# A change to a kernel

A Trainium2 kernel in raw Bass. Each change is traced through the code before it is run; then its result is given, and at the end why.

## The inputs

From the reference program:

~~~python
kernel_name = 'mk_conv_preact_d2_conv_nchw32_b2112d'
_drawn_inputs = setup_inputs
def setup_inputs(seed: int = 0):
    np.random.seed(seed)
    _w = jnp.asarray
    def _rec_inputs():
        import jax
        import jax.numpy as jnp
        _gk = jax.random.key(seed)
        x = -4.117e-05 + 1 * jax.random.normal(jax.random.fold_in(_gk, 1), (8, 32, 512, 512), jnp.float32)
        return x
    x = _rec_inputs()
    def _L0_conv_setup():
        import jax, jax.numpy as jnp
        import numpy as np
        KSIZE = 5
        SIGMA = 1.0
        def _gauss_kernel1d(k: int, sigma: float) -> jnp.ndarray:
            half = (k - 1) * 0.5
            xs = np.linspace(-half, half, k)
            pdf = np.exp(-0.5 * (xs / sigma) ** 2)
            return jnp.asarray(pdf / pdf.sum(), dtype=jnp.float32)
        key = jax.random.key(seed)
        x = jax.random.normal(key, (16, 32, 512, 512), dtype=jnp.float32)
        return {'x': x}
    _L0_conv_all = _L0_conv_setup()
    _L0_conv_in = {k: v for k, v in _L0_conv_all.items() if k in ()}
    del _L0_conv_all
    def _L1_conv_setup():
        import jax, jax.numpy as jnp
        import numpy as np
        NUM_BITS = 8
        QMIN = -2.0 ** (NUM_BITS - 1) + 1.0
        QMAX = 2.0 ** (NUM_BITS - 1) - 1.0
        RUN_MIN, RUN_MAX = (-1.0, 1.0)
        KERNEL, STRIDE, PAD = (3, 1, 1)
        _scale_in = max(max(abs(RUN_MAX), abs(RUN_MIN)) / QMAX, 1e-08)
        INPUT_SCALE = float(2.0 ** np.round(np.log2(_scale_in)))
        def _ste_quant(x, scale):
            xs = x / scale
            return xs + jax.lax.stop_gradient(jnp.round(jnp.clip(xs, QMIN, QMAX)) - xs)
        def _weight_scale(w):
            s = jnp.maximum(jnp.maximum(jnp.abs(jnp.max(w)), jnp.abs(jnp.min(w))) / QMAX, 1e-08)
            return 2.0 ** jnp.round(jnp.log2(s))
        def _adder2d(qx, qw):
            N = qx.shape[0]
            Cout = qw.shape[0]
            patches = jax.lax.conv_general_dilated_patches(qx, (KERNEL, KERNEL), (STRIDE, STRIDE), [(PAD, PAD), (PAD, PAD)])
            _, K, Ho, Wo = patches.shape
            pr = patches.reshape(N, K, Ho * Wo)
            wf = qw.reshape(Cout, K)
            def per_out(wk):
                return -jnp.sum(jnp.abs(pr - wk[None, :, None]), axis=1)
            out = jax.lax.map(jax.checkpoint(per_out), wf)
            return jnp.transpose(out, (1, 0, 2)).reshape(N, Cout, Ho, Wo)
        key = jax.random.key(seed)
        kx, kw = jax.random.split(key)
        x = jax.random.normal(kx, (16, 32, 128, 128), dtype=jnp.float32)
        weight = jax.random.normal(kw, (32, 32, 3, 3), dtype=jnp.float32)
        return {'x': x, 'weight': weight}
    _L1_conv_all = _L1_conv_setup()
    _L1_conv_in = {k: v for k, v in _L1_conv_all.items() if k in ('weight', )}
    del _L1_conv_all
    return {
        "x": x,
        "L1_conv_weight": _L1_conv_in["weight"],
    }
def setup_inputs(seed=0):
    import zlib
    import numpy as np
    out = dict(_drawn_inputs(seed))
    spreads = {}
    factors = {'L1_conv_weight': 2.744}
    for name, (base, spread) in spreads.items():
        noise = np.random.default_rng([zlib.crc32(name.encode()), seed]).standard_normal(out[name].shape)
        drawn = base * np.exp(spread * noise) if base else spread * noise
        out[name] = jnp.asarray(drawn.astype(out[name].dtype))
    for name, factor in factors.items():
        out[name] = (out[name] * factor).astype(out[name].dtype)
    return out
~~~

## The kernel

This version passes the check below. Parts that the changes do not touch are left out, as marked.

~~~python
import concourse.bass as bass
from concourse import mybir
from contextlib import ExitStack
import numpy as np
F32 = mybir.dt.float32
BF16 = mybir.dt.bfloat16
I32 = mybir.dt.int32
I16 = mybir.dt.int16
ALU = mybir.AluOpType
ACT = mybir.ActivationFunctionType
AX = mybir.AxisListType.X
P = 128
N_IMG, C, H, W = 8, 32, 512, 512
BANDS = 4
GROUP_C = 2
TILES = GROUP_C * BANDS
N_GROUPS = N_IMG * C // GROUP_C
XP = W + 4
QP = W + 2
GROUP_N = TILES * W
ROWS = 16
CHUNKS = P // ROWS
N_CHUNKS = N_IMG * CHUNKS
FU = 4
UNITS = C // FU
TAPS = 9
PER_UNIT = FU * TAPS
HALF = UNITS * PER_UNIT // 2
FEAT = ROWS * QP
XT = (ROWS + 2) * QP
QUAD = 4
SETS = 2
RPB = ROWS // QUAD // SETS
UNIT_COLS = RPB * W
MAKERS = (
    "DDDADDDADDDDADDDDADDDADDDADDDADDDDAD",
    "DDADDADDDDADDDDADDDADDDADDDADDDADDDA",
    "DDDDADDDADDADDDADDADDDADDDADDDADDDAD",
    "DDADDDADDDDADDDADDDADDDADDDADDDDDADD",
    "ADDDADDDDADDDADDDADDDDADDDADDDADDDDA",
    "DDDADDADDDDADDDADDDDADDDADDDADDDADDD",
    "ADDDADDDADDDADDDADADDDDADDDADDDADDDD",
    "ADDADDDADDDDADDDADDDADDDADDDADDDDDAD",
)
ORDER = "".join(MAKERS)
N_D, N_A = ORDER.count("D"), ORDER.count("A")
D_SLOTS, A_SLOTS = 4, 2
AHEAD = C // GROUP_C + 2
EPS = 1e-5
Q_SCALE = 128.0
QMAX = 127.0
MAGIC = 1.5 * 2.0 ** 23
BLUR_BANKS = 3
S_HI, S_LO = 2 * UNITS, 0
def blur_taps():
    at = np.linspace(-2.0, 2.0, 5)
    pdf = np.exp(-0.5 * at ** 2)
    return (pdf / pdf.sum()).astype(np.float32)
def slot_of(who, slots):
    total = ORDER.count(who)
    table = []
    for n in range(total):
        slot = n % slots
        if n >= slots:
            before = n - slots
        else:
            before = max(m for m in range(total) if m % slots == slot) - total
        table.append((slot, before + 1))
    return table
def shape_constants():
    k = blur_taps().astype(np.float64)
    own = np.zeros((3, P, P))
    for kind in range(3):
        for out in range(P):
            for d in range(-2, 3):
# ... lines 76 to 84 left out
                own[kind, row, out] += k[d + 2]
    blur = np.stack([own * k[s] for s in range(3)]).transpose(2, 0, 1, 3).reshape(P, 9 * P)
    halo = np.zeros((2, 5, 2, P))
    for s in range(5):
        for r in range(2):
            for out in range(P):
                above, below = (r - 2) - out, P + r - out
                if -2 <= above <= 2:
                    halo[0, s, r, out] = k[above + 2] * k[s]
                if -2 <= below <= 2:
                    halo[1, s, r, out] = k[below + 2] * k[s]
    halo_m = np.zeros((P, P))
    halo_m[:20] = halo.reshape(20, P)
    ident = np.eye(P)
    mean = np.full((P, P), 1.0 / P)
    mean_sq = np.full((P, P), 1.0 / P / 1.0)
    sel = np.zeros((BANDS, C, SETS, FU + 1, SETS, FU, BANDS))
    for b in range(BANDS):
        for s in range(SETS):
            for f in range(FU):
                sel[b, :, s, f, s, f, b] = -2.0 / Q_SCALE
            sel[b, :, s, FU, s, :, b] = -1.0 / Q_SCALE
    band_sum = np.zeros((BANDS, C, QUAD, SETS, FU, BANDS))
    for b in range(BANDS):
        band_sum[b, :, :, :, :, b] = 1.0
    pick = np.zeros((QUAD, SETS, FU, BANDS, FU))
    for f in range(FU):
        pick[:, :, f, :, f] = 1.0 / Q_SCALE
    sign = np.zeros((P, UNITS, FU, TAPS))
    for u in range(UNITS):
        for tap in range(TAPS):
# ... lines 116 to 119 left out
SEL_COLS = SETS * (FU + 1) * 32
KEPT_COLS = 9 * P + 4 * P
SETUP_COLS = P + SEL_COLS + FU + C * TAPS
CONST_COLS = KEPT_COLS + SETUP_COLS
def build(nc, x, weight, consts, out):
    taps = blur_taps().astype(np.float64)
    blur_sum = float(taps.sum() ** 2)
    x1_dram = nc.dram_tensor("x1_scratch", (N_IMG, C, H, W), F32, kind="Internal").ap()
    q_dram = nc.dram_tensor("q_scratch", (N_IMG * C, H + 2, QP), BF16, kind="Internal").ap()
# ... lines 129 to 134 left out
    with ctx:
        def sb(name, shape, dt):
            return ctx.enter_context(nc.sbuf_tensor(name, shape, dt))
        def sem(name):
            return ctx.enter_context(nc.semaphore(name))
        xt = sb("xt", [P, 2 * XT], BF16)
        feat_d = sb("feat_d", [P, D_SLOTS, FEAT], BF16)
        feat_a = sb("feat_a", [P, A_SLOTS, FEAT], BF16)
        res = sb("res", [P, 2, UNIT_COLS], F32)
        s_hi = sb("s_hi", [P, UNIT_COLS], BF16)
        s_lo = sb("s_lo", [P, UNIT_COLS], BF16)
        qw = sb("qw", [P, C * TAPS], F32)
        neg_qw = sb("neg_qw", [P, C * TAPS], F32)
        sel = sb("sel", [P, SETS * (FU + 1), 32], BF16)
        ident_bf = sb("ident_bf", [P, P], BF16)
        bias = sb("bias", [P, UNITS], F32)
        xin = sb("xin", [P, 2, TILES, XP], F32)
        halo = sb("halo", [20, BANDS, W], F32)
        q_int = sb("q_int", [P, TILES, XP], I16)
        kept = sb("kept", [P, KEPT_COLS], F32)
        centre = sb("centre", [P, 3, P], F32)
        x_stats = sb("x_stats", [P, 2], F32)
        x1_stats = sb("x1_stats", [P, 2], F32)
        stats6 = sb("stats6", [P, TILES, 6], F32)
        stats6_x1 = sb("stats6_x1", [P, TILES, 6], F32)
        moment = sb("moment", [P, 5], F32)
        neg_half = sb("neg_half", [P, 1], F32)
        spread = sb("spread", [P, 4], F32)
        coef1 = sb("coef1", [P, 2, 3], F32)
        coef2 = sb("coef2", [P, 2], F32)
        small = sb("small", [P, 8], F32)
        q_out = q_int[:, :, :].bitcast(BF16)
        q_rows = q_out[:, :, 1:1 + QP]
        blur_m = kept[:, 0:9 * P].rearrange("p (s k m) -> p s k m", s=3, k=3)
# ... lines 169 to 182 left out
        sums = ctx.enter_context(nc.psum_tensor("sums", [P, 2, UNIT_COLS], F32))
        blurred = ctx.enter_context(nc.psum_tensor("blurred", [P, BLUR_BANKS, W], F32))
        scal = ctx.enter_context(nc.psum_tensor("scal", [P, W], F32))
# ... lines 186 to 191 left out
        x_loaded, reflected, halo_loaded = sem("x_loaded"), sem("reflected"), sem("halo_loaded")
        x_seen, x1_seen, act_step = sem("x_seen"), sem("x1_seen"), sem("act_step")
        sum1, sum2, copied1, copied2 = sem("sum1"), sem("sum2"), sem("copied1"), sem("copied2")
        spread1, spread2, coefs1_ready, coefs2_ready = sem("spread1"), sem("spread2"), sem("coefs1_ready"), sem("coefs2_ready")
        pool_step, centre_ready = sem("pool_step"), sem("centre_ready")
        tile_blurred, x1_ready, x1_stored = sem("tile_blurred"), sem("x1_ready"), sem("x1_stored")
        q_int_ready, q_ready, q_stored = sem("q_int_ready"), sem("q_ready"), sem("q_stored")
        kept_loaded, setup_loaded, w_loaded = sem("kept_loaded"), sem("setup_loaded"), sem("w_loaded")
        border_clear, border_stored = sem("border_clear"), sem("border_stored")
        passed = sem("passed")
        setup_v, setup_t, neg_ready = sem("setup_v"), sem("setup_t"), sem("neg_ready")
        block = ctx.enter_context(nc.Block())
        FINISH_AT = 1
        EVICT_AT = 6
        S_STEPS = (106, 110, 114, 118, 122, 126, 130, 134, 138)
        S_HI_STEP = 8
        S_TAKE_STEP = 10
        S_LO_STEP = 13
        MEAN_STEPS = (90, 98, 113, 121)
        COPY_STEPS = (96, 103, 119, 126)
        CENTRE_STEP = 133
        BLUR_STEPS = (1, 3, 5, 7, 9, 11, 13, 15, 17, 19, 21, 23, 25, 27, 29, 31, 34, 36, 38, 40, 42, 44, 46, 48, 50, 52, 54, 56, 58, 60,
            62, 64, 67, 69, 71, 73, 75, 77, 79, 81, 83, 85, 87, 89, 91, 93, 95, 98)
        X1_STEPS = (17, 29, 42, 55, 67, 80, 93, 106)
        QUANTISE_STEP = 136
        CLIP_STEP = 141
        FIRST_MEANS = (26, 30, 4, 7)
        X_STATS_STEPS = (78, 81, 84, 87)
        X1_STATS_STEPS = (40, 64, 88, 109)
        D_TABLE, A_TABLE = slot_of("D", D_SLOTS), slot_of("A", A_SLOTS)
        PREP_CHUNKS = (N_GROUPS - AHEAD) // 2
        def wait_counted(engine, semaphore, count):
            engine.wait_ge(semaphore, count)
            engine.sem_inc(passed, 1)
        @block.sync
        def _(sync):
            def load_x(g, p):
                sync.dma_start(xin[:, p, :, 2:2 + W], x_tiles[:, bass.ds(g * TILES, TILES), :]).then_inc(x_loaded, 16)
            def load_halo(p, ch):
                t = ch * BANDS
                for s in range(5):
                    sync.dma_start(halo[2 * s:2 * s + 2, 1:4, :], xin[P - 2:P, p, t:t + 3, s:s + W]).then_inc(halo_loaded, 16)
                    sync.dma_start(halo[10 + 2 * s:12 + 2 * s, 0:3, :], xin[0:2, p, t + 1:t + 4, s:s + W]).then_inc(halo_loaded, 16)
            def halo_first(g, p, blurred_before):
                wait_counted(sync, reflected, 4 * g + 4)
                if blurred_before is not None:
                    wait_counted(sync, tile_blurred, blurred_before)
                load_halo(p, 0)
            def halo_second(g, p):
                wait_counted(sync, tile_blurred, 8 * g + 4)
                load_halo(p, 1)
            def store_x1(g, p):
                wait_counted(sync, x1_ready, 8 * g + 8)
                sync.dma_start(x1_tiles_v[:, bass.ds(g * TILES, TILES), :], xin[:, p, :, 2:2 + W]).then_inc(x1_stored, 16)
            def next_x(g, p, following):
                wait_counted(sync, q_int_ready, g + 1)
                wait_counted(sync, x1_stored, 16 * g + 16)
                load_x(following, p)
            def store_q(g):
                wait_counted(sync, q_ready, g + 1)
                for ch in range(GROUP_C):
                    sync.dma_start(q_dram[bass.ds(g * GROUP_C + ch, 1), 1:1 + H, :].rearrange("c (b k) w -> k (c b) w", k=P),
                                   q_rows[:, ch * BANDS:(ch + 1) * BANDS, :]).then_inc(q_stored, 16)
            def load_chunk(k):
                img, part, slot = k // CHUNKS, k % CHUNKS, k % 2
                for b in range(BANDS):
                    sync.dma_start(xt[C * b:C * b + C, bass.ds(slot * XT, XT)],
                                   q_flat[bass.ds(img * C, C), bass.ds(part * FEAT + b * P * QP, XT)]).then_inc(xt_loaded, 16)
            def unit_rows(rows, k, u, j, s):
                return rows[bass.ds((k // CHUNKS) * (C * BANDS) + u * (FU * BANDS), FU * BANDS),
                            bass.ds((k % CHUNKS) * (ROWS * W) + (SETS * j + s) * UNIT_COLS, UNIT_COLS)]
            def unit_part(u, j, s):
                at = 32 * j + FU * BANDS * s
                return res[at:at + FU * BANDS, u % 2, :]
            def load_res(k, u):
                for j in range(QUAD):
                    for s in range(SETS):
                        sync.dma_start(unit_part(u, j, s), unit_rows(x1_rows, k, u, j, s)).then_inc(res_loaded[u % 2], 16)
            def store_unit(k, u):
                wait_counted(sync, sums_free, UNITS * k + (u + 3))
                for j in range(QUAD):
                    for s in range(SETS):
                        sync.dma_start(unit_rows(out_rows, k, u, j, s), unit_part(u, j, s)).then_inc(out_stored[u % 2], 16)
                wait_counted(sync, out_stored[u % 2], (UNITS // 2 * k + (u // 2 + 1)) * (16 * QUAD * SETS))
# ... lines 276 to 293 left out
            sync.wait_ge(border_stored, 16 * N_IMG)
            sync.wait_ge(q_stored, 32 * (C // GROUP_C))
            load_chunk(0)
            store_x1(AHEAD - 1, (AHEAD - 1) % 2)
# ... lines 298 to 300 left out
            store_q(AHEAD - 1)
            def iteration(k, half, prep, last):
                g = 2 * k + half + AHEAD
                for v in range(UNITS // 2):
                    u = half * (UNITS // 2) + v
                    if prep and v == 1:
                        halo_second(g, half)
                    if prep and v == 3:
                        halo_first(g + 1, 1 - half, 8 * g + 8)
                        store_x1(g, half)
                        next_x(g, half, (g + 2) % N_GROUPS)
                        store_q(g)
                    store_unit(k, u)
                    if u + 2 < UNITS:
                        load_res(k, u + 2)
                    elif not last:
                        load_res(k + 1, u + 2 - UNITS)
            def chunks(first, end, prep, last):
                with sync.Fori(first, end) as k:
                    if not last:
                        if prep:
                            wait_counted(sync, q_stored, 32 * (2 * k + AHEAD))
                        else:
                            sync.wait_ge(q_stored, 32 * N_GROUPS)
                        wait_counted(sync, xt_loaded, 64 * k + 64)
                        load_chunk(k + 1)
                    for half in range(2):
                        iteration(k, half, prep, last)
            chunks(0, PREP_CHUNKS, True, False)
            chunks(PREP_CHUNKS, N_CHUNKS - 1, False, False)
            chunks(N_CHUNKS - 1, N_CHUNKS, False, True)
            sync.wait_ge(x_loaded, 16 * (N_GROUPS + 2))
            sync.wait_ge(halo_loaded, 320 * N_GROUPS + 160)
        @block.gpsimd
        def _(pool):
            def reflect(g, p):
                wait_counted(pool, x_loaded, 16 * g + 16)
                for dst, src in ((0, 4), (1, 3), (W + 2, W), (W + 3, W - 1)):
                    nc.gpsimd.tensor_copy(xin[:, p, :, dst:dst + 1], xin[:, p, :, src:src + 1]).then_inc(reflected, 1)
            def chain(base, instructions, done):
                for n, make in enumerate(instructions):
                    if n:
                        wait_counted(pool, pool_step, base + n)
                    ins = make()
                    if n < len(instructions) - 1:
                        ins.then_inc(pool_step, 1)
                    else:
                        ins.then_inc(done, 1)
            def two(o, a, b, op):
                return lambda: nc.gpsimd.tensor_tensor(o, a, b, op)
            def spread_of(stats, mean, d, square):
                return [two(d, stats[:, 0:1], mean, ALU.add), two(square, d, d, ALU.mult)]
            spread_x = spread_of(x_stats, moment[:, 0:1], spread[:, 0:1], spread[:, 1:2])
            spread_x1 = spread_of(x1_stats, moment[:, 3:4], spread[:, 2:3], spread[:, 3:4])
            def coefs_x(p):
                scale, shift, std = coef1[:, p, 0:1], coef1[:, p, 1:2], coef1[:, p, 2:3]
                return [two(scale, moment[:, 1:2], neg_half[:, :], ALU.pow), two(shift, moment[:, 2:3], scale, ALU.mult),
                        two(std, moment[:, 1:2], scale, ALU.mult)]
            scale2, shift2 = coef2[:, 0:1], coef2[:, 1:2]
            coefs_x1 = [two(scale2, moment[:, 4:5], neg_half[:, :], ALU.pow), two(shift2, moment[:, 3:4], scale2, ALU.mult)]
            def first_coefs(g, p, at):
                reflect(g, p)
                wait_counted(pool, x_seen, g + 1)
                wait_counted(pool, copied1, 2 * g + 1)
                chain(at, spread_x, spread1)
                wait_counted(pool, copied1, 2 * g + 2)
                chain(at + 1, coefs_x(p), coefs1_ready)
            def second_coefs(g, at):
                wait_counted(pool, x1_seen, g + 1)
                wait_counted(pool, copied2, 2 * g + 1)
                chain(at, spread_x1, spread2)
                wait_counted(pool, copied2, 2 * g + 2)
                chain(at + 1, coefs_x1, coefs2_ready)
            pool.wait_ge(kept_loaded, 16)
# ... lines 375 to 379 left out
                    second_coefs(g, 5 * g + 6)
        @block.scalar
        def _(act):
            junk = q_out[:, :, 2:2 + W]
            def x1_tile(g, p, i):
                if i == 0:
                    act.wait_ge(coefs1_ready, g + 1)
                act.wait_ge(tile_blurred, 8 * g + i + 1)
                nc.scalar.activation(xin[:, p, i, 2:2 + W], blurred[:, (i + 2) % BLUR_BANKS, :], ACT.Identity,
                                     bias=coef1[:, p, 1:2], scale=coef1[:, p, 0:1]).then_inc(x1_ready, 1)
            def quantise(g, p):
                act.wait_ge(coefs2_ready, g + 1)
                if not (isinstance(g, int) and g == 0):
                    act.wait_ge(q_stored, 32 * g)
                nc.scalar.activation(q_int[:, :, 2:2 + W], xin[:, p, :, 2:2 + W], ACT.Identity,
                                     bias=coef2[:, 1:2], scale=coef2[:, 0:1]).then_inc(q_int_ready, 1)
            def evict_unit(unit, u):
                act.wait_ge(unit_done, unit + 1)
                nc.scalar.activation(res[:, u % 2, :], sums[:, u % 2, :], ACT.Identity, bias=bias[:, u:u + 1]).then_inc(sums_free, 1)
            def keep_s_hi(k):
                act.wait_ge(s_summed, k + 1)
                nc.scalar.activation(s_hi[:, :], blurred[:, 0:2, :].rearrange("p a w -> p (a w)"), ACT.Identity, scale=-1.0).then_inc(s_hi_ready, 1)
            def keep_s_lo(k):
                act.wait_ge(s_rest, k + 1)
                nc.scalar.activation(s_lo[:, :], blurred[:, 0:2, :].rearrange("p a w -> p (a w)"), ACT.Identity, scale=-1.0).then_inc(s_lo_ready, 1)
            act.sem_inc(sums_free, 2)
            act.wait_ge(border_stored, 16 * N_IMG)
            for g in range(AHEAD):
                if g:
                    quantise(g - 1, (g - 1) % 2)
                for i in range(3):
                    x1_tile(g, g % 2, i)
                for i in range(3, TILES):
                    x1_tile(g, g % 2, i)
            quantise(AHEAD - 1, (AHEAD - 1) % 2)
            act.wait_ge(neg_ready, 1)
            def prep_step(g, p, step):
                if step in X1_STEPS:
                    x1_tile(g, p, X1_STEPS.index(step))
                if step == QUANTISE_STEP:
                    quantise(g, p)
            def iteration(k, prep):
                source = act.snap((k % 2) * XT)
                made = act.snap(k * N_A)
                a = 0
                for i, who in enumerate(ORDER):
                    u, at = i // PER_UNIT, i % PER_UNIT
                    tap, f = at // FU, at % FU
                    half, step = i // HALF, i % HALF
                    if who == "A":
                        slot, used = A_TABLE[a]
                        wait_counted(act, feat_a_free, made + (used + A_SLOTS))
                        nc.scalar.activation(feat_a[:, slot, :], xt[:, bass.ds(source + (tap // 3) * QP, FEAT)], ACT.Relu,
                                             bias=neg_qw[:, (u * FU + f) * TAPS + tap:(u * FU + f) * TAPS + tap + 1]).then_inc(feat_a_ready, 1)
                        a += 1
                    if at == EVICT_AT:
                        if u:
                            evict_unit(UNITS * k + (u - 1), u - 1)
                        elif prep:
                            with act.If(k):
                                evict_unit(UNITS * k - 1, UNITS - 1)
                        else:
                            evict_unit(UNITS * k - 1, UNITS - 1)
                    if half == 0 and step == S_HI_STEP:
                        keep_s_hi(k)
                    if half == 0 and step == S_LO_STEP:
                        keep_s_lo(k)
                    if prep:
                        prep_step(2 * k + half + AHEAD, half, step)
            def chunks(first, end, prep):
                with act.Fori(first, end) as k:
                    act.wait_ge(xt_loaded, 64 * k + 64)
                    iteration(k, prep)
            chunks(0, PREP_CHUNKS, True)
# ... lines 454 to 456 left out
        def _(dve):
# ... lines 458 to 461 left out
            n = [0]
            def chained(ins):
                n[0] += 1
                ins.then_inc(setup_v, 1)
                dve.wait_ge(setup_v, n[0])
            dve.wait_ge(w_loaded, 16 * BANDS)
            dve.wait_ge(kept_loaded, 16)
            dve.wait_ge(setup_loaded, 16)
            chained(nc.vector.tensor_copy(ident_bf[:, :], ident))
            chained(nc.vector.tensor_copy(sel[:, :, :].rearrange("p f m -> p (f m)"), sel_f32))
# ... lines 472 to 475 left out
            n[0] += 1
            dve.wait_ge(setup_t, 1)
            chained(nc.vector.tensor_reduce(wrow[:, 0:1], scal[0:1, 0:P], AX, ALU.max))
            chained(nc.vector.tensor_scalar(wrow[:, 0:1], wrow[:, 0:1], float(np.float32(1.0 / QMAX)), 1e-8, ALU.mult, ALU.max))
# ... lines 480 to 482 left out
            n[0] += 1
            dve.wait_ge(setup_t, 2)
            chained(nc.vector.tensor_copy(small[:, 3:4], scal[:, P:P + 1]))
            chained(nc.vector.tensor_scalar(qw[:, :], qw[:, :], small[:, 3:4], QMAX, ALU.mult, ALU.min))
            chained(nc.vector.tensor_scalar(qw[:, :], qw[:, :], -QMAX, MAGIC, ALU.max, ALU.add))
            chained(nc.vector.tensor_scalar(qw[:, :], qw[:, :], MAGIC, None, ALU.subtract))
            nc.vector.tensor_scalar(neg_qw[:, :], qw[:, :], -1.0, None, ALU.mult).then_inc(neg_ready, 1)
            chained(nc.vector.tensor_tensor(signed, qw[:, :], sign, ALU.mult))
            nc.vector.tensor_reduce(wsum, signed.rearrange("p (f t) -> p f t", t=TAPS), AX, ALU.add).then_inc(setup_v, 1)
            n[0] += 1
            dve.wait_ge(setup_t, 3)
            chained(nc.vector.tensor_tensor(picked, scal[:, 2 * P:2 * P + C].rearrange("p (a f) -> p a f", f=FU),
                                            pick.rearrange("p (a f) -> p a f", a=1).broadcast_to([P, UNITS, FU]), ALU.mult))
            chained(nc.vector.tensor_reduce(bias[:, :], picked, AX, ALU.add))
            def see_tiles(g, p, part, of, first, last, seen):
                for i in range(first, last):
                    ins = nc.vector.bn_stats(part[:, i, :], xin[:, p, i, 2:2 + W])
                if last == TILES:
                    ins.then_inc(act_step, 1)
                    wait_counted(dve, act_step, 2 * g + 3 if seen is x1_seen else 1 if isinstance(g, int) and g == 0 else 2 * g)
                    nc.vector.bn_aggr(of[:, :], part[:, :, :].rearrange("p t s -> p (t s)")).then_inc(seen, 1)
            def x_tiles_seen(g, p, quarter):
                if quarter == 0:
                    dve.wait_ge(x_loaded, 16 * g + 16)
                see_tiles(g, p, stats6, x_stats, 2 * quarter, 2 * quarter + 2, x_seen)
            def x1_tiles_seen(g, p, quarter):
                dve.wait_ge(x1_ready, 8 * g + 2 * quarter + 2)
                see_tiles(g, p, stats6_x1, x1_stats, 2 * quarter, 2 * quarter + 2, x1_seen)
            def copy_sum(g, n):
                dve.wait_ge(sum1 if n < 2 else sum2, 2 * g + n % 2 + 1)
                if n == 0:
                    nc.vector.tensor_scalar(moment[:, 2:3], scal[:, 0:1], -blur_sum, None, ALU.mult)
                    nc.vector.tensor_scalar(moment[:, 0:1], scal[:, 0:1], -1.0, None, ALU.mult).then_inc(copied1, 1)
                elif n == 1:
                    nc.vector.tensor_scalar(moment[:, 1:2], scal[:, 1:2], EPS, None, ALU.add).then_inc(copied1, 1)
                elif n == 2:
                    nc.vector.tensor_scalar(moment[:, 3:4], scal[:, 2:3], -1.0, None, ALU.mult).then_inc(copied2, 1)
                else:
                    nc.vector.tensor_scalar(moment[:, 4:5], scal[:, 3:4], EPS, Q_SCALE ** -2, ALU.add, ALU.mult).then_inc(copied2, 1)
            def make_centre(g, p):
                dve.wait_ge(coefs1_ready, g + 1)
                if not (isinstance(g, int) and g == 0):
                    dve.wait_ge(tile_blurred, 8 * g)
                nc.vector.scalar_tensor_tensor(out=centre[:, :, :], in0=ident.rearrange("p (a m) -> p a m", a=1).broadcast_to([P, 3, P]),
                                               scalar=coef1[:, p, 2:3], in1=blur_m[:, 2, :, :], op0=ALU.mult, op1=ALU.add).then_inc(centre_ready, 1)
            def clip_q(g):
                dve.wait_ge(q_int_ready, g + 1)
                nc.vector.tensor_scalar(q_out[:, :, 2:2 + W], q_int[:, :, 2:2 + W], -QMAX, QMAX, ALU.max, ALU.min).then_inc(q_ready, 1)
            for quarter in range(4):
                x_tiles_seen(0, 0, quarter)
            copy_sum(0, 0)
            copy_sum(0, 1)
            make_centre(0, 0)
            for g in range(AHEAD):
                if g:
                    x1_tiles_seen(g - 1, (g - 1) % 2, 3)
                    copy_sum(g - 1, 2)
                    copy_sum(g - 1, 3)
                    clip_q(g - 1)
                for quarter in range(2):
                    x1_tiles_seen(g, g % 2, quarter)
                for quarter in range(4):
                    x_tiles_seen(g + 1, (g + 1) % 2, quarter)
                copy_sum(g + 1, 0)
                copy_sum(g + 1, 1)
                x1_tiles_seen(g, g % 2, 2)
                make_centre(g + 1, (g + 1) % 2)
            x1_tiles_seen(AHEAD - 1, (AHEAD - 1) % 2, 3)
            copy_sum(AHEAD - 1, 2)
            copy_sum(AHEAD - 1, 3)
            clip_q(AHEAD - 1)
            def prep_step(g, p, step):
                if step in X_STATS_STEPS:
                    x_tiles_seen(g + 1, 1 - p, X_STATS_STEPS.index(step))
                if step in X1_STATS_STEPS:
                    x1_tiles_seen(g, p, X1_STATS_STEPS.index(step))
                if step in COPY_STEPS:
                    which = COPY_STEPS.index(step)
                    copy_sum(g + 1 if which < 2 else g, which)
                if step == CENTRE_STEP:
                    make_centre(g + 1, 1 - p)
                if step == CLIP_STEP:
                    clip_q(g)
            def iteration(k, prep):
                source = dve.snap((k % 2) * XT)
                made = dve.snap(k * N_D)
                d = 0
                for i, who in enumerate(ORDER):
                    u, at = i // PER_UNIT, i % PER_UNIT
                    tap, f = at // FU, at % FU
                    half, step = i // HALF, i % HALF
                    if who == "D":
                        slot, used = D_TABLE[d]
                        dve.wait_ge(feat_d_free, made + (used + D_SLOTS))
                        nc.vector.tensor_scalar(feat_d[:, slot, :], xt[:, bass.ds(source + (tap // 3) * QP, FEAT)],
                                                qw[:, (u * FU + f) * TAPS + tap:(u * FU + f) * TAPS + tap + 1], None, ALU.max).then_inc(feat_d_ready, 1)
                        d += 1
                    if prep:
                        prep_step(2 * k + half + AHEAD, half, step)
            def chunks(first, end, prep):
                with dve.Fori(first, end) as k:
                    dve.wait_ge(xt_loaded, 64 * k + 64)
                    iteration(k, prep)
            chunks(0, PREP_CHUNKS, True)
            chunks(PREP_CHUNKS, N_CHUNKS, False)
        @block.tensor
        def _(pe):
# ... lines 590 to 592 left out
            pe.wait_ge(setup_v, 6)
            nc.tensor.matmul(scal[0:1, 0:P], small[:, 2:3], ident, start=True, stop=True).then_inc(setup_t, 1)
            pe.wait_ge(setup_v, 11)
            nc.tensor.matmul(scal[:, P:P + 1], ones_row, wrow[:, 2:3], start=True, stop=True).then_inc(setup_t, 1)
            pe.wait_ge(setup_v, 17)
            nc.tensor.matmul(scal[:, 2 * P:2 * P + C], band_sum, wsum, start=True, stop=True).then_inc(setup_t, 1)
            pe.wait_ge(setup_v, 19)
            def group_mean(g, n):
                seen, spread_ready, summed = (x_seen, spread1, sum1) if n < 2 else (x1_seen, spread2, sum2)
                stats = x_stats if n < 2 else x1_stats
                if n % 2 == 0:
                    pe.wait_ge(seen, g + 1)
                    nc.tensor.matmul(scal[:, n:n + 1], mean_m, stats[:, 0:1], start=True, stop=True).then_inc(summed, 1)
                else:
                    pe.wait_ge(spread_ready, g + 1)
                    nc.tensor.matmul(scal[:, n:n + 1], mean_m, spread[:, n:n + 1], start=True, stop=False)
                    nc.tensor.matmul(scal[:, n:n + 1], mean_sq_m, stats[:, 1:2], start=False, stop=True).then_inc(summed, 1)
            def blur_piece(g, p, n, after_s=None):
                i, s = n // 6, n % 6
                band = i % BANDS
                kind = 0 if band == 0 else 2 if band == BANDS - 1 else 1
                dst = blurred[:, (i + 2) % BLUR_BANKS, :]
                if n == 0:
                    pe.wait_ge(centre_ready, g + 1)
                    pe.wait_ge(reflected, 4 * g + 4)
                if s == 0 and i >= BLUR_BANKS:
                    pe.wait_ge(x1_ready, 8 * g + (i - 2))
                elif s == 0 and i < 2 and not (isinstance(g, int) and g == 0):
                    pe.wait_ge(x1_ready, 8 * g + (i - 1))
                if s == 0 and i == 1 and after_s is not None:
                    pe.wait_ge(s_lo_ready, after_s + 1)
# ... lines 624 to 630 left out
            def sum_s(slot, tap, done):
                for s in range(SETS):
                    for r in range(RPB):
                        for j in range(QUAD):
                            at = slot * XT + ((SETS * j + s) * RPB + r + tap // 3) * QP + tap % 3
                            ins = nc.tensor.matmul(blurred[32 * j:32 * j + 32, r, :], sel[:, s * (FU + 1) + FU, :], xt[:, at:at + W],
                                                   start=(tap == 0 and s == 0), stop=(tap == TAPS - 1 and s == SETS - 1))
                if done:
                    ins.then_inc(s_summed, 1)
            def take_s_hi(k):
                pe.wait_ge(s_hi_ready, k + 1)
                for r in range(RPB):
                    ins = nc.tensor.matmul(blurred[:, r, :], ident_bf[:, :], s_hi[:, r * W:(r + 1) * W], start=False, stop=True,
                                           skip_group_check=True)
                ins.then_inc(s_rest, 1)
            for n in range(2):
                group_mean(0, n)
# ... lines 648 to 656 left out
            pe.wait_ge(xt_loaded, 64)
            pe.wait_ge(x1_ready, 8 * AHEAD)
            for tap in range(TAPS):
                sum_s(0, tap, tap == TAPS - 1)
            def sum_feature(u, tap, f, slot, feat, free):
                kw = tap % 3
                for s in range(SETS):
                    for r in range(RPB):
                        for j in range(QUAD):
                            at = ((SETS * j + s) * RPB + r) * QP + kw
                            ins = nc.tensor.matmul(sums[32 * j:32 * j + 32, u % 2, r * W:(r + 1) * W], sel[:, s * (FU + 1) + f, :], feat[:, slot, at:at + W],
                                                   start=(tap == 0 and f == 0 and s == 0), stop=False)
                ins.then_inc(free, 1)
            def finish_unit(unit, k, u):
                pe.wait_ge(s_lo_ready, k + 1)
                pe.wait_ge(res_loaded[u % 2], (UNITS // 2 * k + (u // 2 + 1)) * (16 * QUAD * SETS))
                for r in range(RPB):
                    dst = sums[:, u % 2, r * W:(r + 1) * W]
                    nc.tensor.matmul(dst, ident_bf[:, :], s_hi[:, r * W:(r + 1) * W], start=False, stop=False)
                    nc.tensor.matmul(dst, ident_bf[:, :], s_lo[:, r * W:(r + 1) * W], start=False, stop=False)
                for r in range(RPB):
                    ins = nc.tensor.matmul(sums[:, u % 2, r * W:(r + 1) * W], ident, res[:, u % 2, r * W:(r + 1) * W], start=False, stop=True)
                ins.then_inc(unit_done, 1)
            def prep_step(k, g, p, step):
                if step in BLUR_STEPS:
                    for n, at in enumerate(BLUR_STEPS):
                        if at == step:
                            blur_piece(g, p, n, k if p == 0 else None)
                if step in MEAN_STEPS:
                    which = MEAN_STEPS.index(step)
                    group_mean(g + 1 if which < 2 else g, which)
            def iteration(k, prep, last):
                parity = pe.snap(k % 2)
                d_made, a_made = pe.snap(k * N_D), pe.snap(k * N_A)
                d = a = 0
                for i, who in enumerate(ORDER):
                    u, at = i // PER_UNIT, i % PER_UNIT
                    tap, f = at // FU, at % FU
                    half, step = i // HALF, i % HALF
                    g = 2 * k + half + AHEAD
                    if at == 0:
                        pe.wait_ge(sums_free, UNITS * k + (u + 1))
                    if who == "D":
                        pe.wait_ge(feat_d_ready, d_made + (d + 1))
                        sum_feature(u, tap, f, D_TABLE[d][0], feat_d, feat_d_free)
                        d += 1
                    else:
                        pe.wait_ge(feat_a_ready, a_made + (a + 1))
                        sum_feature(u, tap, f, A_TABLE[a][0], feat_a, feat_a_free)
                        a += 1
                    if at == FINISH_AT:
                        if u:
                            finish_unit(UNITS * k + (u - 1), k, u - 1)
                        elif prep:
                            with pe.If(k):
                                finish_unit(UNITS * k - 1, k - 1, UNITS - 1)
                        else:
                            finish_unit(UNITS * k - 1, k - 1, UNITS - 1)
                    if half == 0 and step == S_TAKE_STEP:
                        take_s_hi(k)
                    if half == 1 and not last and step in S_STEPS:
                        at_tap = S_STEPS.index(step)
                        if at_tap == 0:
                            pe.wait_ge(xt_loaded, 64 * k + 128)
                            pe.wait_ge(x1_ready, 8 * g + 8 if prep else 8 * N_GROUPS)
                        with pe.If(parity):
                            sum_s(0, at_tap, at_tap == TAPS - 1)
                        with pe.If(1 - parity):
                            sum_s(1, at_tap, at_tap == TAPS - 1)
                    if prep:
                        prep_step(k, g, half, step)
            def chunks(first, end, prep, last):
                with pe.Fori(first, end) as k:
                    pe.wait_ge(xt_loaded, 64 * k + 64)
                    iteration(k, prep, last)
# ... lines 732 to 735 left out
def kernel(x, L1_conv_weight):
    import concourse.bacc as bacc
    from concourse.bass_utils import run_bass_kernel_spmd
    nc = bacc.Bacc("TRN2", target_bir_lowering=False, num_devices=1)
    arrays = {"x": np.ascontiguousarray(x), "weight": np.ascontiguousarray(L1_conv_weight), "consts": shape_constants()}
    args = [nc.dram_tensor(n, a.shape, mybir.dt.from_np(a.dtype), kind="ExternalInput").ap() for n, a in arrays.items()]
    out = nc.dram_tensor("out", (N_IMG, C, H, W), F32, kind="ExternalOutput").ap()
    build(nc, *args, out)
    return run_bass_kernel_spmd(nc, [arrays], core_ids=[0]).results[0]["out"]
~~~

## The check

Each version is built for the chip and then run in the instruction-level simulator with its race detector on. The run must end, and the outputs must be finite and agree with the reference within bounds. A version can fail by a data race, a semaphore race, a deadlock, NaN or inf, wrong values, a read of memory that it has not written, or a refusal by the build. The simulator fills memory that was never written with NaN and refuses most reads of bytes that still belong to an earlier tile.

## Change 1, to the kernel above

~~~diff
--- before.py
+++ after.py
@@ -34,13 +34,13 @@
 UNIT_COLS = RPB * W
 MAKERS = (
     "DDDADDDADDDDADDDDADDDADDDADDDADDDDAD",
-    "DDADDADDDDADDDDADDDADDDADDDADDDADDDA",
-    "DDDDADDDADDADDDADDADDDADDDADDDADDDAD",
-    "DDADDDADDDDADDDADDDADDDADDDADDDDDADD",
-    "ADDDADDDDADDDADDDADDDDADDDADDDADDDDA",
-    "DDDADDADDDDADDDADDDDADDDADDDADDDADDD",
-    "ADDDADDDADDDADDDADADDDDADDDADDDADDDD",
-    "ADDADDDADDDDADDDADDDADDDADDDADDDDDAD",
+    "DDADDDADDDDADDDADDDADDDDADDDADDDADDD",
+    "DDADDDDDDADDDADDDADDDADDDDADDDADDDAD",
+    "DDDDADDDDADDDADDDADDDADDDADDDDDADDDA",
+    "DDDADDDADDDDADDDADDDADDDADDDADDDDADD",
+    "DADDDADDDDADDDADDDADDDDADDDADDDADDDD",
+    "DADDDDDDADDDADDDADDDADDDDADDDADDDADD",
+    "DDADDDDDADDDADDDADDDADDDDADDADDDDDAD",
 )
 ORDER = "".join(MAKERS)
 N_D, N_A = ORDER.count("D"), ORDER.count("A")
@@ -97,7 +97,7 @@
     halo_m[:20] = halo.reshape(20, P)
     ident = np.eye(P)
     mean = np.full((P, P), 1.0 / P)
-    mean_sq = np.full((P, P), 1.0 / P / 1.0)
+    mean_sq = np.full((P, P), 1.0 / P / GROUP_N)
     sel = np.zeros((BANDS, C, SETS, FU + 1, SETS, FU, BANDS))
     for b in range(BANDS):
         for s in range(SETS):
@@ -155,8 +155,8 @@
         centre = sb("centre", [P, 3, P], F32)
         x_stats = sb("x_stats", [P, 2], F32)
         x1_stats = sb("x1_stats", [P, 2], F32)
-        stats6 = sb("stats6", [P, TILES, 6], F32)
-        stats6_x1 = sb("stats6_x1", [P, TILES, 6], F32)
+        x1_part = sb("x1_part", [P, TILES], F32)
+        x1_junk = sb("x1_junk", [P, TILES], F32)
         moment = sb("moment", [P, 5], F32)
         neg_half = sb("neg_half", [P, 1], F32)
         spread = sb("spread", [P, 4], F32)
@@ -207,8 +207,8 @@
         S_HI_STEP = 8
         S_TAKE_STEP = 10
         S_LO_STEP = 13
-        MEAN_STEPS = (90, 98, 113, 121)
-        COPY_STEPS = (96, 103, 119, 126)
+        MEAN_STEPS = (79, 86, 114, 121)
+        COPY_STEPS = (85, 91, 119, 126)
         CENTRE_STEP = 133
         BLUR_STEPS = (1, 3, 5, 7, 9, 11, 13, 15, 17, 19, 21, 23, 25, 27, 29, 31, 34, 36, 38, 40, 42, 44, 46, 48, 50, 52, 54, 56, 58, 60,
             62, 64, 67, 69, 71, 73, 75, 77, 79, 81, 83, 85, 87, 89, 91, 93, 95, 98)
@@ -216,8 +216,9 @@
         QUANTISE_STEP = 136
         CLIP_STEP = 141
         FIRST_MEANS = (26, 30, 4, 7)
-        X_STATS_STEPS = (78, 81, 84, 87)
-        X1_STATS_STEPS = (40, 64, 88, 109)
+        X_SUM_STEP = 70
+        X_SQUARE_STEP = 76
+        X1_SQUARE_STEP = 110
         D_TABLE, A_TABLE = slot_of("D", D_SLOTS), slot_of("A", A_SLOTS)
         PREP_CHUNKS = (N_GROUPS - AHEAD) // 2
         def wait_counted(engine, semaphore, count):
@@ -349,7 +350,7 @@
             def two(o, a, b, op):
                 return lambda: nc.gpsimd.tensor_tensor(o, a, b, op)
             def spread_of(stats, mean, d, square):
-                return [two(d, stats[:, 0:1], mean, ALU.add), two(square, d, d, ALU.mult)]
+                return [two(d, stats[:, 0:1], mean, ALU.subtract), two(square, d, d, ALU.mult)]
             spread_x = spread_of(x_stats, moment[:, 0:1], spread[:, 0:1], spread[:, 1:2])
             spread_x1 = spread_of(x1_stats, moment[:, 3:4], spread[:, 2:3], spread[:, 3:4])
             def coefs_x(p):
@@ -386,11 +387,28 @@
                     act.wait_ge(coefs1_ready, g + 1)
                 act.wait_ge(tile_blurred, 8 * g + i + 1)
                 nc.scalar.activation(xin[:, p, i, 2:2 + W], blurred[:, (i + 2) % BLUR_BANKS, :], ACT.Identity,
-                                     bias=coef1[:, p, 1:2], scale=coef1[:, p, 0:1]).then_inc(x1_ready, 1)
+                                     bias=coef1[:, p, 1:2], scale=coef1[:, p, 0:1], accum_out=x1_part[:, i:i + 1]).then_inc(x1_ready, 1)
+            def x_sum(g, p):
+                act.wait_ge(x_loaded, 16 * g + 16)
+                if not (isinstance(g, int) and g < 2):
+                    act.wait_ge(q_stored, 32 * (g - 1))
+                nc.scalar.activation(junk, xin[:, p, :, 2:2 + W], ACT.Identity, scale=-1.0 / GROUP_N,
+                                     accum_out=x_stats[:, 0:1]).then_inc(act_step, 1)
+            def x_square(g, p):
+                act.wait_ge(act_step, 1 if isinstance(g, int) and g == 0 else 2 * g)
+                nc.scalar.activation(junk, xin[:, p, :, 2:2 + W], ACT.Square, bias=x_stats[:, 0:1],
+                                     accum_out=x_stats[:, 1:2]).then_inc(x_seen, 1)
+            def x1_square(g, p):
+                act.wait_ge(x1_ready, 8 * g + 8)
+                nc.scalar.activation(x1_junk[:, :], x1_part[:, :], ACT.Identity, scale=-1.0 / GROUP_N,
+                                     accum_out=x1_stats[:, 0:1]).then_inc(act_step, 1)
+                act.wait_ge(act_step, 2 * g + 3)
+                if not (isinstance(g, int) and g == 0):
+                    act.wait_ge(q_stored, 32 * g)
+                nc.scalar.activation(junk, xin[:, p, :, 2:2 + W], ACT.Square, bias=x1_stats[:, 0:1],
+                                     accum_out=x1_stats[:, 1:2]).then_inc(x1_seen, 1)
             def quantise(g, p):
                 act.wait_ge(coefs2_ready, g + 1)
-                if not (isinstance(g, int) and g == 0):
-                    act.wait_ge(q_stored, 32 * g)
                 nc.scalar.activation(q_int[:, :, 2:2 + W], xin[:, p, :, 2:2 + W], ACT.Identity,
                                      bias=coef2[:, 1:2], scale=coef2[:, 0:1]).then_inc(q_int_ready, 1)
             def evict_unit(unit, u):
@@ -404,18 +422,30 @@
                 nc.scalar.activation(s_lo[:, :], blurred[:, 0:2, :].rearrange("p a w -> p (a w)"), ACT.Identity, scale=-1.0).then_inc(s_lo_ready, 1)
             act.sem_inc(sums_free, 2)
             act.wait_ge(border_stored, 16 * N_IMG)
+            x_sum(0, 0)
+            x_square(0, 0)
             for g in range(AHEAD):
                 if g:
+                    x1_square(g - 1, (g - 1) % 2)
                     quantise(g - 1, (g - 1) % 2)
                 for i in range(3):
                     x1_tile(g, g % 2, i)
+                x_sum(g + 1, (g + 1) % 2)
+                x_square(g + 1, (g + 1) % 2)
                 for i in range(3, TILES):
                     x1_tile(g, g % 2, i)
+            x1_square(AHEAD - 1, (AHEAD - 1) % 2)
             quantise(AHEAD - 1, (AHEAD - 1) % 2)
             act.wait_ge(neg_ready, 1)
             def prep_step(g, p, step):
                 if step in X1_STEPS:
                     x1_tile(g, p, X1_STEPS.index(step))
+                if step == X_SUM_STEP:
+                    x_sum(g + 1, 1 - p)
+                if step == X_SQUARE_STEP:
+                    x_square(g + 1, 1 - p)
+                if step == X1_SQUARE_STEP:
+                    x1_square(g, p)
                 if step == QUANTISE_STEP:
                     quantise(g, p)
             def iteration(k, prep):
@@ -494,29 +524,15 @@
             chained(nc.vector.tensor_tensor(picked, scal[:, 2 * P:2 * P + C].rearrange("p (a f) -> p a f", f=FU),
                                             pick.rearrange("p (a f) -> p a f", a=1).broadcast_to([P, UNITS, FU]), ALU.mult))
             chained(nc.vector.tensor_reduce(bias[:, :], picked, AX, ALU.add))
-            def see_tiles(g, p, part, of, first, last, seen):
-                for i in range(first, last):
-                    ins = nc.vector.bn_stats(part[:, i, :], xin[:, p, i, 2:2 + W])
-                if last == TILES:
-                    ins.then_inc(act_step, 1)
-                    wait_counted(dve, act_step, 2 * g + 3 if seen is x1_seen else 1 if isinstance(g, int) and g == 0 else 2 * g)
-                    nc.vector.bn_aggr(of[:, :], part[:, :, :].rearrange("p t s -> p (t s)")).then_inc(seen, 1)
-            def x_tiles_seen(g, p, quarter):
-                if quarter == 0:
-                    dve.wait_ge(x_loaded, 16 * g + 16)
-                see_tiles(g, p, stats6, x_stats, 2 * quarter, 2 * quarter + 2, x_seen)
-            def x1_tiles_seen(g, p, quarter):
-                dve.wait_ge(x1_ready, 8 * g + 2 * quarter + 2)
-                see_tiles(g, p, stats6_x1, x1_stats, 2 * quarter, 2 * quarter + 2, x1_seen)
             def copy_sum(g, n):
                 dve.wait_ge(sum1 if n < 2 else sum2, 2 * g + n % 2 + 1)
                 if n == 0:
-                    nc.vector.tensor_scalar(moment[:, 2:3], scal[:, 0:1], -blur_sum, None, ALU.mult)
-                    nc.vector.tensor_scalar(moment[:, 0:1], scal[:, 0:1], -1.0, None, ALU.mult).then_inc(copied1, 1)
+                    nc.vector.tensor_scalar(moment[:, 2:3], scal[:, 0:1], blur_sum, None, ALU.mult)
+                    nc.vector.tensor_copy(moment[:, 0:1], scal[:, 0:1]).then_inc(copied1, 1)
                 elif n == 1:
                     nc.vector.tensor_scalar(moment[:, 1:2], scal[:, 1:2], EPS, None, ALU.add).then_inc(copied1, 1)
                 elif n == 2:
-                    nc.vector.tensor_scalar(moment[:, 3:4], scal[:, 2:3], -1.0, None, ALU.mult).then_inc(copied2, 1)
+                    nc.vector.tensor_copy(moment[:, 3:4], scal[:, 2:3]).then_inc(copied2, 1)
                 else:
                     nc.vector.tensor_scalar(moment[:, 4:5], scal[:, 3:4], EPS, Q_SCALE ** -2, ALU.add, ALU.mult).then_inc(copied2, 1)
             def make_centre(g, p):
@@ -528,34 +544,21 @@
             def clip_q(g):
                 dve.wait_ge(q_int_ready, g + 1)
                 nc.vector.tensor_scalar(q_out[:, :, 2:2 + W], q_int[:, :, 2:2 + W], -QMAX, QMAX, ALU.max, ALU.min).then_inc(q_ready, 1)
-            for quarter in range(4):
-                x_tiles_seen(0, 0, quarter)
             copy_sum(0, 0)
             copy_sum(0, 1)
             make_centre(0, 0)
             for g in range(AHEAD):
                 if g:
-                    x1_tiles_seen(g - 1, (g - 1) % 2, 3)
                     copy_sum(g - 1, 2)
                     copy_sum(g - 1, 3)
                     clip_q(g - 1)
-                for quarter in range(2):
-                    x1_tiles_seen(g, g % 2, quarter)
-                for quarter in range(4):
-                    x_tiles_seen(g + 1, (g + 1) % 2, quarter)
                 copy_sum(g + 1, 0)
                 copy_sum(g + 1, 1)
-                x1_tiles_seen(g, g % 2, 2)
                 make_centre(g + 1, (g + 1) % 2)
-            x1_tiles_seen(AHEAD - 1, (AHEAD - 1) % 2, 3)
             copy_sum(AHEAD - 1, 2)
             copy_sum(AHEAD - 1, 3)
             clip_q(AHEAD - 1)
             def prep_step(g, p, step):
-                if step in X_STATS_STEPS:
-                    x_tiles_seen(g + 1, 1 - p, X_STATS_STEPS.index(step))
-                if step in X1_STATS_STEPS:
-                    x1_tiles_seen(g, p, X1_STATS_STEPS.index(step))
                 if step in COPY_STEPS:
                     which = COPY_STEPS.index(step)
                     copy_sum(g + 1 if which < 2 else g, which)
@@ -602,6 +605,10 @@
                 stats = x_stats if n < 2 else x1_stats
                 if n % 2 == 0:
                     pe.wait_ge(seen, g + 1)
+                    if n == 2:
+                        pe.wait_ge(copied1, 2 * g + 4)
+                    elif not (isinstance(g, int) and g < 2):
+                        pe.wait_ge(copied2, 2 * g - 2)
                     nc.tensor.matmul(scal[:, n:n + 1], mean_m, stats[:, 0:1], start=True, stop=True).then_inc(summed, 1)
                 else:
                     pe.wait_ge(spread_ready, g + 1)
~~~

### Trace

1. Hunks in order.
- MAKERS: seven of eight rows change, so `ORDER`, `N_D`, `N_A`, `D_TABLE`, `A_TABLE` change.
- `mean_sq` becomes 1/P/GROUP_N.
- `stats6`, `stats6_x1` go; `x1_part`, `x1_junk` [P,8] F32 come.
- MEAN_STEPS and COPY_STEPS move; statistics steps become 70, 76, 110.
- Pool's `spread_of` subtracts instead of adding.
- Scalar: `accum_out` on `x1_tile`; new `x_sum`, `x_square`, `x1_square` use `junk`, `x_stats`, `x1_stats`, `act_step`, `x_seen`, `x1_seen`; the `q_stored` wait leaves `quantise`.
- Vector: `see_tiles` and its callers go; signs in `copy_sum` flip.
- Tensor: `group_mean` gains waits on `copied1` and `copied2`.

2. Maker tables. Row 2 splits as 3+4+5+4+4+5+4+4+3 = 36; row 3 as 3+7+4+4+4+5+4+4+1 = 36. `slot_of` reads totals from `ORDER`, so any count works. With N_A even, n=0 has before = -2 and waits `made + 1`; n=1 has before = -1 and waits `made + 2`. Both are correct for two slots, including the wrap into the next chunk. All three engines walk the same `ORDER`.

3. Does the arithmetic agree? GROUP_N = 8*512 = 4096. `x_sum` uses `scale=-1.0 / GROUP_N`, so x_stats[:,0] = -m_p. `x_square` gives sum (x-m_p)^2. The matmul makes scal[:,0] = -m, copied to moment[:,0]. Pool forms d = -m_p + m, then d². scal[:,1] = mean(d²) + sum/(P*4096), the variance. The shift is moment[:,2]*scale = blur_sum*(-m)*scale, the same value as the old `-blur_sum` times +m. For x1, `x1_part` holds eight tile sums, and their scaled sum is -m_p; moment[:,3] = -m and shift2 = -m*scale2. All sign changes match. The Trainium skill's page on activation tables says the accumulator adds the fp32 results, so the bf16 `junk` output costs no accuracy there.

4. `act_step` by hand. x_sum(0) makes 1, x_square(0) waits 1. At g=0 x_sum(1) makes 2 and x_square(1) waits 2. At g=1 x1_square(0) makes 3 and waits 2*0+3 = 3; x_sum(2) makes 4 and the wait is 4. At dynamic g=60, x_sum(61) makes 122 and x1_square(60) makes 123, its wait being 123. At g=127, x_sum(128) makes 256 and x1_square(127) makes 257. Only Scalar increments it now, each increment followed by its exact wait. The `wait_counted` on Vector that went with the old block is gone together with its sole use.

5. Do the junk writes hit live q data? `junk` aliases `q_int` and `q_out`, columns 2 to 513. x_sum(g+1) waits `q_stored >= 32 * g`, meaning groups 0..g-1 are stored, each 2*16. quantise(g-1) and clip_q(g-1) precede that store. For x_sum(0) and x_sum(1) nothing has been quantised, and `border_stored` has been waited. quantise(g) lost its wait, but x1_square(g) waits 32*g immediately before. Bf16 columns 1 and 514 stay untouched, so the borders keep their zeros.

6. Writes on the same engine to `junk`. x_sum to x_square is closed by `act_step`. x_square(g+1) to x1_square(g): `x1_ready >= 8*g+8` is raised by x1_tile instructions issued afterwards on the strict FIFO Scalar engine, and the `act_step` wait is likewise on a later instruction. x1_square to quantise: `coefs2_ready` descends from `x1_seen`. x_square(0) to x_sum(1): `coefs1_ready` descends from `x_seen`.

7. Rewrites of the statistics. x_sum(g+1) overwrites x_stats, which Pool and Tensor read for g. x1_tile(g,0) earlier waited `coefs1_ready >= g+1`, after `copied1 2g+2`, after `sum1`. x1_square(g) overwrites x1_stats after quantise(g-1) waited `coefs2_ready >= g`. `x1_part` is read by x1_square, completed through `act_step`, before x1_tile(g+1,0) writes it. All eight columns are written before that read, and accumulators write x_stats and x1_stats before any reader.

8. xin. x_sum(g+1) waits `x_loaded >= 16*(g+1)+16`. next_x(g) reloads the slot only after `q_int_ready g+1`, which follows x1_square(g). x1_tile(g+1,0) writes xin only after `coefs1_ready`, hence after x_square(g+1) has read it. Last trip g=127: x_sum(128) needs 16*129, and the wrapped loads reach 16*130.

9. The `scal` bank. Vector reads must not meet Tensor writes in that bank. group_mean(g,2) waits `copied1 >= 2g+4`, the copies of g+1. group_mean(g+1,0) waits `copied2 >= 2(g+1)-2 = 2g`, the copies of g-1. mean(1,0) has no such wait, but it needs `x_seen 2`, which comes after x1_tile(0,0) and so after `copied1 2`. Odd n waits on the spread, which follows the even copy. mean(0,2), at g=1, needs `copied1 >= 4`, given by copy_sum(1,0) and copy_sum(1,1), which Vector issues at g=0. The bank is covered.

10. Can `moment` be overwritten early? copy_sum(g+1,0) follows make_centre(g), which waited `coefs1_ready g+1`; copy_sum(g,2) follows clip_q(g-1), which waited `q_int_ready g`, hence after the Pool reads.

11. Deadlock in the steady loop. Scalar x_sum at 70 needs q_stored of g-1, which sync issues at v==3 of the previous half. x_square 76, Tensor mean 79, Vector copy 85, Pool, Tensor mean 86, Vector copy 91: each waits only for an earlier step. Last x1_tile at 106 follows blur 98; x1_square 110, mean 114, copy 119, mean 121, copy 126, centre 133, quantise 136, clip 141. At 114 the wait for `copied1` looks to 91. Tensor's wait for `x1_ready` at 106 needs Scalar's step 106 only. No cycle.

12. Deadlock in the prologue. x_sum(g+1) needs store_q(g-1) while Scalar has issued only x1_tile 0..2 of g. Blur tile 4 needs `x1_ready 8g+2`; mean(g-1,2) and (g-1,3), if `FIRST_MEANS` places them at pieces 4 and 7, precede any wait on tile 1 or later of g; halo_second(g) needs `tile_blurred 8g+4`, and tile 3 needs only `x1_ready 8g+1`. So three x1 tiles suffice. mean(g+1,0) at piece 26 lies in tile 4, also served. Sync's prologue order and Tensor's prologue loop are in left-out lines; a wait for the whole of group g ahead of store_q(g-1) would close a cycle, and no printed line shows one.

13. Legality. The new activations read SBUF F32, write SBUF bf16 or F32, take [P,1] F32 bias and accumulators; `tensor_copy` from PSUM runs on Vector. Pool's subtract has SBUF operands only. SBUF use shrinks from 384 to 64 bytes per partition.

14. Weighing: no fault found. The riskiest new access is the `junk` write of x_sum over the q tile, closed by `act.wait_ge(q_stored, 32 * (g - 1))`. The residual risk is the unseen sync order of the prologue, which could only deadlock. Forecast: the version should pass.

Verdict before the run: it passes the check (chance of passing: 87 in 100).

### Result

The version passed the check. It also gave the right result on a Trainium2 chip.

## Why change 1 passed

A near version failed with a data race:

~~~text
PsumBankConflict: PSUM bank conflict (core 0): PE WRITE(scal) and the earlier DVE READ(scal) both use PSUM bank 7, partitions 0-31, and nothing orders them: the earlier instruction is DVE instruction #150 and engine PE is only synchronized with DVE instructions through #149.
Prior Instruction I-4318 : DVE TensorScalarPtr wait:S[sum1]>=38 out=[dt.float32@moment_set+1:[[5, 128], [1, 1]]] in=[dt.float32@scal_set+1:[[512, 128], [1, 1]], 0.00001] op0=AluOpType.add reverse0=False op1=AluOpType.bypass reverse1=False apply_transpose=False is_tensor_scalar_addr=False is_scalar_tensor_tensor=False is_tensor_tensor_scan=False negate_second_output=False  update:S[copied1]++1
[cut]
~~~

From that version to this one:

~~~diff
--- before.py
+++ after.py
@@ -606,4 +606,8 @@
                 if n % 2 == 0:
                     pe.wait_ge(seen, g + 1)
+                    if n == 2:
+                        pe.wait_ge(copied1, 2 * g + 4)
+                    elif not (isinstance(g, int) and g < 2):
+                        pe.wait_ge(copied2, 2 * g - 2)
                     nc.tensor.matmul(scal[:, n:n + 1], mean_m, stats[:, 0:1], start=True, stop=True).then_inc(summed, 1)
                 else:
~~~

The place most easily broken is the `scal` bank. Tensor writes the means there and Vector reads them in `copy_sum`. In the kernel before the change `x1_seen` came from Vector's own `bn_aggr`, issued after the `x` copies of group g+1, so Tensor's wait on it covered them. Change 1 moves `x1_seen` to Scalar, which does not cover the last of those reads.

The near version lacks only the added waits. Its message names a read waiting `sum1>=38`. Since 2g+2 = 38 gives g = 18 = `AHEAD`, this is `copy_sum(18, 1)`. The Tensor write is likely `group_mean(17, 2)`, after the prologue loop (its call is left out). Earlier trips were likely ordered by the `centre_ready` wait in the next group's `blur_piece`; here no such piece need come first.

`pe.wait_ge(copied1, 2 * g + 4)` gives 38 at g = 17, the count after both copies of groups 0 to 18. `pe.wait_ge(copied2, 2 * g - 2)` does the same for an `x` mean against the `x1` copies of g-2; without it alone, not run. The rule is in the message (one PSUM bank, nothing orders them) and in the Trainium skill's PSUM page: two engines must not access one bank and quadrant at once. The chip run agrees for the passing version.

The trace in hindsight. Step 9 decided it: it checked both new waits against the copies of g+1 and g-1 and found the bank covered. Its worked case, `mean(0,2)`, was not the exposed one; the near version fails at the read waiting for 38, that of group 18. Step 14 ranked the `junk` write above this bank, though the near version's run shows the bank needed an added wait. Step 12 rested on left-out lines (Sync's and Tensor's prologue order); the pass settles its doubt about a closed cycle there.

To carry over. When the increment of a semaphore moves from one engine to another, list the reads that the old engine's program order covered, and check that each later PSUM write to the same bank now waits for them, including the first one after a prologue loop.
